# A change to a kernel

A Trainium2 kernel in raw Bass. Each change is traced through the code before it is run; then its result is given, and at the end why.

## The inputs

From the reference program:

~~~python
kernel_name = 'mk_perceiver_d2_seqx_r4_e1a62c'
~~~

The reference program's inputs, by name, type and shape:

~~~text
x: float32 [32, 32, 512]
ctx_512: float32 [32, 257, 128]
L0_xattn_Wq: float32 [2048, 512]
L0_xattn_w_kc_q: float32 [16, 128, 384]
L0_xattn_w_kc_kv: float32 [16, 128, 128]
L0_xattn_W_qr: float32 [16, 384, 64]
L0_xattn_W_kr: float32 [16, 128, 64]
L0_xattn_Wo: float32 [512, 2048]
L0_attn_Wq: float32 [512, 512]
L0_attn_bq: float32 [512]
L0_attn_Wk: float32 [512, 64]
L0_attn_bk: float32 [64]
L0_attn_Wv: float32 [512, 64]
L0_attn_bv: float32 [64]
L0_attn_Wo: float32 [512, 512]
L0_attn_bo: float32 [512]
L0_ffn_SU_ug: float32 [512]
L0_ffn_SU_dp: float32 [2048]
L0_ffn_Wscale_ug: float32 [4096]
L0_ffn_Wscale_dp: float32 [512]
L0_ffn_W_up: float32 [2048, 512]
L0_ffn_W_gate: float32 [2048, 512]
L0_ffn_W_down: float32 [512, 2048]
L1_xattn_Wq: float32 [2048, 512]
L1_xattn_w_kc_q: float32 [16, 128, 384]
L1_xattn_w_kc_kv: float32 [16, 128, 128]
L1_xattn_W_qr: float32 [16, 384, 64]
L1_xattn_W_kr: float32 [16, 128, 64]
L1_xattn_Wo: float32 [512, 2048]
L1_attn_w_qkv: float32 [512, 1536]
L1_attn_w_out: float32 [512, 512]
L1_attn_q_gamma: float32 [32]
L1_attn_k_gamma: float32 [32]
L1_ffn_gate_weight: float32 [32, 512]
L1_ffn_gate_up_proj: float32 [32, 384, 512]
L1_ffn_down_proj: float32 [32, 512, 192]
L1_ffn_layer_alpha: float32 []
~~~

## The kernel

This version passes the check below. Parts that the changes do not touch are left out, as marked.

~~~python
from contextlib import ExitStack
import numpy as np
import concourse.bass as bass
from concourse import mybir
ALU = mybir.AluOpType
ACT = mybir.ActivationFunctionType
F32 = mybir.dt.float32
F32R = mybir.dt.float32r
U32 = mybir.dt.uint32
AX_X = mybir.AxisListType.X
P = 128
BANK = 512
B, S, D = 32, 32, 512
TOK = B * S
NT = TOK // P
# ... lines 16 to 21 left out
AH, DH = 16, 32
# ... lines 23 to 43 left out
    def __init__(self, sem, base=0):
        self.sem, self.base = sem, base
# ... lines 46 to 48 left out
    def wait_ge(self, signal, n):
        value = signal.base + n
        if n > 0 and self.passed.get(id(signal.sem), 0) < value:
            self.e.wait_ge(signal.sem, value)
            self.passed[id(signal.sem)] = value
# ... lines 54 to 56 left out
    def take(self, name, total):
        if name not in self.sems:
            self.sems[name] = self.ctx.enter_context(self.nc.semaphore(f"s_{name}"))
        base = self.total.get(name, 0)
        self.total[name] = base + total
        return Signal(self.sems[name], base)
# ... lines 63 to 70 left out
class Shared:
# ... lines 72 to 75 left out
        banks = ctx.enter_context(nc.psum_tensor("banks", [P, 8, BANK], F32))
        self.psum = lambda first, n=1: banks[:, first:first + n, :].rearrange("p a n -> p (a n)")
# ... lines 78 to 86 left out
        take = self.signals.take
# ... lines 88 to 93 left out
        self.normed = take("normed", 0)
# ... lines 95 to 102 left out
    def statistics(self, dve, g):
# ... lines 104 to 108 left out
        dve.e.tensor_scalar(self.rstd[:, i:i + 1], self.moments[:, i, 1:2], 1e-5, None, ALU.add).then_inc(self.stat.sem, 1)
    def root(self, pool, g):
# ... lines 111 to 122 left out
    def normalise(self, dve, g, use):
# ... lines 124 to 126 left out
        dve.e.tensor_scalar(self.xn[use % 3][:], self.x[:, i, :], self.moments[:, i, 0:1], self.rstd[:, i:i + 1],
                            ALU.subtract, ALU.mult).then_inc(self.normed.sem, 1)
    def turn(self, pe, g, use, bank):
        pe.wait_ge(self.ident_landed, 16)
        pe.wait_ge(self.normed, g + 1)
# ... lines 132 to 137 left out
        self.sh, self.k, self.ap, self.src, self.n = sh, k, ap, src, n
# ... lines 139 to 145 left out
class Stage:
    def __init__(self, sh, number, left):
        self.sh, self.g0, self.left = sh, NT * number, left
        take = sh.signals.take
        self.rows = [sh.add_rows([(sh.turned, self.g0 + i + 1)]) for i in range(NT)]
        self.take = take
# ... lines 152 to 156 left out
    def root(self, pool, i):
# ... lines 158 to 168 left out
class LatentAttention(Stage):
# ... lines 170 to 172 left out
        self.after = None
# ... lines 174 to 180 left out
        sb, take, sh = self.sb, self.take, self.sh
# ... lines 182 to 188 left out
        self.pT = [tuple(sb(f"pT_{v}{i}", [P, LC, BANK], F32R) for v in ("hi", "lo")) for i in range(2)]
        self.kvs = [tuple(sb(f"kvs_{v}{i}", [P, LC, DC], F32R) for v in ("hi", "lo")) for i in range(2)]
# ... lines 191 to 235 left out
    def load_context(self, sp, b):
# ... lines 237 to 241 left out
        sp.e.dma_start(raw[:, LC, :], ctx[b, L - 1:L, :].to_broadcast([P, DC])).then_inc(landed.sem, 16)
    def pool_attention(self, pool):
# ... lines 244 to 246 left out
        for b in range(B + self.LAG_VALUES + BPT):
# ... lines 248 to 250 left out
            if 0 <= t < B:
                kv, (hi, lo) = self.kv[t % 5], self.kvs[t % 2]
                pool.wait_ge(self.mixed, t - 1)
                pool.e.tensor_copy(hi[:], kv[:, 0:LC, :]).then_inc(self.kv_split.sem, 1)
                pool.wait_ge(self.kv_split, 2 * t + 1)
                pool.e.tensor_tensor(lo[:], kv[:, 0:LC, :], hi[:], ALU.subtract).then_inc(self.kv_split.sem, 1)
# ... lines 257 to 261 left out
    def rotate_keys(self, pool, b):
# ... lines 263 to 268 left out
        pool.e.tensor_tensor(dst[:], raw[:], self.kcos[:], ALU.mult).then_inc(self.rope.sem, 1)
        if b:
            pool.wait_ge(self.rope, 5 * (b - 1) + 4)
        pool.e.tensor_tensor(rot[:, :, 0:hw], raw[:, :, hw:DC], self.ksin[:, :, 0:hw], ALU.mult).then_inc(self.rope.sem, 1)
        pool.e.tensor_tensor(rot[:, :, hw:DC], raw[:, :, 0:hw], self.ksin[:, :, hw:DC], ALU.mult).then_inc(self.rope.sem, 1)
        pool.wait_ge(self.rope, 5 * b + 3)
        pool.e.tensor_tensor(dst[:], dst[:], rot[:], ALU.add).then_inc(self.rope.sem, 1)
# ... lines 276 to 337 left out
    def mix(self, pe, b):
        if b == 0:
            pe.wait_ge(self.wn_set, self.FIRST - 1)
        pe.wait_ge(self.ctx_set, b)
        pe.wait_ge(self.pT_hi, 2 * b + 2)
        pe.wait_ge(self.pT_lo, 2 * b + 2)
        pe.wait_ge(self.kv_split, 2 * b + 2)
        accumulate(pe, self.c_bank, [p for c in range(LC) for p in parts(
            cut(self.kvs[b % 2], slice(None), c), cut(self.pT[b % 2], slice(None), c))]).then_inc(self.mixed.sem, 1)
# ... lines 347 to 390 left out
    def vector_attention(self, dve):
        self.queries_done(dve)
        for b in range(B + self.LAG_VALUES + BPT):
# ... lines 394 to 396 left out
            if 0 <= v < B:
                dve.wait_ge(self.mixed, v + 1)
                dve.e.tensor_scalar(self.of_batch(v), self.c_bank, self.kvT[v % 4][:, LC * P:LC * P + 1], None,
                                    ALU.add).then_inc(self.ctx_set.sem, 1)
            if 0 <= t < B:
                for c in range(LC):
                    hi, lo = cut(self.pT[t % 2], slice(None), c)
                    dve.wait_ge(self.pT_hi, 2 * t + c + 1)
                    dve.e.tensor_tensor(lo, self.t_bank[:, c * BANK:(c + 1) * BANK], hi, ALU.subtract).then_inc(self.pT_lo.sem, 1)
# ... lines 406 to 410 left out
            if o >= 0 and o % BPT == BPT - 1:
                i = o // BPT
                dve.wait_ge(self.projected, i + 1)
                dve.e.tensor_tensor(self.sh.x[:, i, :], self.sh.x[:, i, :], self.o_bank, ALU.add).then_inc(self.x_set.sem, 1)
                dve.wait_ge(self.x_set, i + 1)
                self.next_statistics(dve, i)
    def find_peak(self, dve, b):
# ... lines 418 to 425 left out
        dve.e.tensor_scalar(neg, mx, -1.0, 0.0, ALU.mult, ALU.min).then_inc(self.peak.sem, 1)
    def weigh(self, dve, b):
        dst, (sums, tail, rec) = self.prob[b % 3], (self.small[b % 4][:, n, :] for n in (2, 3, 4))
        dve.wait_ge(self.exped, 5 * b + 5)
        dve.e.tensor_tensor(sums, sums, tail, ALU.add).then_inc(self.weighed.sem, 1)
# ... lines 431 to 433 left out
        for r in range(4):
            dve.e.tensor_scalar(dst[:, r, :], dst[:, r, :], rec[:, r:r + 1], None, ALU.mult).then_inc(self.weighed.sem, 1)
class FoldedQueries(LatentAttention):
# ... lines 437 to 441 left out
            self.hT = tuple(sb(f"hT_{v}", [P, KD, TOK], F32R) for v in ("hi", "lo"))
            self.t1 = [sb(f"t1_{i}", [RR, XK]) for i in range(2)]
            self.t2 = [sb(f"t2_{i}", [P, DC]) for i in range(2)]
            self.mq = [tuple(sb(f"mq_{v}{i}", [P, KD * DC], F32R) for v in ("hi", "lo")) for i in range(2)]
# ... lines 446 to 461 left out
        use = self.small_use[n, h]
# ... lines 463 to 497 left out
        bank = self.small_bank(pe, 1, h)
# ... lines 499 to 503 left out
        bank = self.small_bank(pe, 2, h)
# ... lines 505 to 507 left out
        bank = self.small_bank(pe, 3, h)
# ... lines 509 to 543 left out
    def vector(self, dve):
# ... lines 545 to 550 left out
        for h in range(XH + 3):
# ... lines 552 to 567 left out
            if 0 <= f < XH:
                hi, lo = self.mq[f % 2]
                dve.wait_ge(self.mq_hi, f + 1)
                dve.e.tensor_tensor(lo[:], self.sh.psum(4 + self.small_use[3, f] % 2), hi[:], ALU.subtract).then_inc(self.mq_lo.sem, 1)
# ... lines 572 to 580 left out
class RotatedQueries(LatentAttention):
    def __init__(self, sh, name, number, left, arena, left_early):
# ... lines 583 to 586 left out
        with ExitStack() as part:
            sb, take = (lambda n, shape, dt=F32: self.sb(n, shape, dt, part)), self.take
            self.u = [sb(f"u{i}", [P, QC, DC]) for i in range(2)]
            self.qh = [tuple(sb(f"qh_{v}{i}", [P, BANK], F32R) for v in ("hi", "lo")) for i in range(2)]
            self.turn_part = [sb(f"turn_part{i}", [P, 2, BANK]) for i in range(2)]
            self.y = [sb(f"y{i}", [P, QC, BANK]) for i in range(3)]
            self.ws = [tuple(sb(f"ws_{v}{i}", [P, KD * XK + DCQ], F32R) for v in ("hi", "lo")) for i in range(2)]
            self.cosq, self.sinq = sb("cosq", [P, QC, P]), sb("sinq", [P, QC, P])
            self.hT = tuple(sb(f"hT_{v}", [P, KD, TOK], F32R) for v in ("hi", "lo"))
# ... lines 596 to 603 left out
        self.sin_set, self.cos_set = take("sin_set", 2 * n), take("cos_set", 2 * n)
# ... lines 605 to 627 left out
    def rows_early(self, dve, i):
        if i == 0:
            self.begin_early(dve)
            self.kcq_low(dve, 0)
            self.kcq_low(dve, 1)
        self.normalise(dve, i)
        if i:
            self.rows_lo(dve, i - 1)
# ... lines 636 to 665 left out
        accumulate(pe, self.sh.psum(self.ASK), [p for c in range(KD) for p in parts(
            cut(self.ws[h % 2], slice(None), slice(c * XK, (c + 1) * XK)), self.tokens(c, t))]).then_inc(self.asked.sem, 1)
    def fold_u(self, pe, h):
        bank = self.sh.psum(self.SMALL)
# ... lines 670 to 678 left out
    def widen(self, pe, k):
        h, t = self.units[k]
        if k >= 2:
            pe.wait_ge(self.sin_set, 2 * (k - 1))
            pe.wait_ge(self.cos_set, 2 * (k - 1))
# ... lines 684 to 771 left out
    def table(self, ap, n):
        return ap.rearrange("p c (i n) -> p c i n", i=1).to_broadcast([P, n, BANK // P, P])
    def by_tile(self, ap, n):
        return ap.rearrange("p (c i n) -> p c i n", c=n, n=P)
    def rotate(self, dve, k):
# ... lines 777 to 779 left out
        for c in range(2):
            dve.e.tensor_tensor(self.by_tile(self.turn_part[k % 2][:, 1 - c, :], 1), self.by_tile(self.wide(k, c), 1),
                                self.table(self.sinq[:, c:c + 1], 1), ALU.mult).then_inc(self.sin_set.sem, 1)
        dve.wait_ge(self.narrowed, k - 2)
        for c, m in ((0, 2), (2, 1)):
# ... lines 785 to 788 left out
            dve.e.tensor_tensor(self.by_tile(out, m), self.by_tile(self.wide(k, c, m), m),
                                self.table(self.cosq[:, c:c + m], m), ALU.mult).then_inc(self.cos_set.sem, 1)
    def query_lo(self, dve, k):
        hi, lo = self.qh[k % 2]
        dve.wait_ge(self.qh_hi, k + 1)
        dve.e.tensor_tensor(lo[:], self.sh.psum(self.ASK), hi[:], ALU.subtract).then_inc(self.qh_lo.sem, 1)
# ... lines 795 to 799 left out
    def gpsimd(self, pool):
        self.begin(pool)
        for k in range(len(self.units)):
# ... lines 803 to 805 left out
            pool.e.tensor_tensor(self.by_tile(buf[:], 1), self.by_tile(buf[:], 1), self.table(self.sinq[:, 2:3], 1),
                                 ALU.mult).then_inc(self.rest_sin.sem, 1)
            pool.wait_ge(self.sin_set, 2 * k + 2)
            pool.wait_ge(self.cos_set, 2 * k + 1)
            pool.e.tensor_tensor(y[:, 0:2], y[:, 0:2], self.turn_part[k % 2][:],
                                 ALU.add).then_inc(self.pair_set.sem, 1)
            pool.wait_ge(self.rest_sin, k + 1)
            pool.wait_ge(self.cos_set, 2 * k + 2)
            pool.e.tensor_tensor(y[:, 2], y[:, 2], buf[:], ALU.add).then_inc(self.rest_set.sem, 1)
# ... lines 815 to 822 left out
class SelfAttention(Stage):
    def __init__(self, sh, name, number, left, arena, groups, normed, left_early):
        super().__init__(sh, number, left)
        self.name, self.groups, self.normed, self.left_early = name, groups, normed, left_early
        self.tpg, self.kw, self.vw = AT // groups, groups * P, groups * P if normed else groups * DH
        kw, vw, take = self.kw, self.vw, self.take
        def sb(n, shape, dt=F32):
            return arena.enter_context(sh.nc.sbuf_tensor(f"{name}_{n}", shape, dt))
        def row_buffers(n):
            return [tuple(sb(f"hT_{v}{i}", [P, KD, P], F32R) for v in ("hi", "lo")) for i in n]
        def tables():
            self.mask = sb("mask", [P, S])
            if normed:
                self.cosg, self.sing = sb("cosg", [P, 2, DH]), sb("sing", [P, 2, DH])
                self.gam = sb("gam", [P, 4, DH])
# ... lines 838 to 842 left out
        self.w_q, self.w_k, self.w_v = (tuple(sb(f"{key}_{v}", [P, KD, n], F32R) for v in ("hi", "lo"))
                                        for key, n in (("wq", D), ("wk", kw), ("wv", vw)))
        if not normed:
            tables()
        if normed:
            self.sq, self.part_c, self.part_s = ([sb(f"{key}{w}", [P, *shape]) for w in range(2)] for key, shape in (
                ("sq", (D,)), ("part_c", (AH, DH)), ("part_s", (AH, DH))))
        self.hT += row_buffers(range(2, 3))
        self.qkv = [[sb(f"{key}{i}", [P, n]) for i in range(3)] for key, n in (("qn", D), ("kn", kw), ("vn", vw))]
        self.qTb = [sb(f"qTb{i}", [P, AT, P]) for i in range(2)]
        self.pr = [sb(f"pr{i}", [P, AH, S]) for i in range(2)]
# ... lines 854 to 856 left out
        self.tiny = sb("tiny", [P, NT, 8, AH])
        if normed:
            tables()
        self.n_tabs = 9 if normed else 5
# ... lines 861 to 865 left out
        self.tabs_set = take("tabs_set", 2 if normed else 0)
        self.qkv_made = take("qkv_made", 3 * NT)
        if normed:
            self.squared, self.copied = take("squared", 2 * NT), take("copied", 2 * NT)
# ... lines 870 to 876 stand in the diff
        self.qT_set = take("qT_set", NT)
        self.kbd_act, self.kbd_dve = take("kbd_act", 2 * NT), take("kbd_dve", 2 * NT)
        self.vbd_act, self.vbd_dve = take("vbd_act", 8 * NT), take("vbd_dve", 8 * NT)
        self.scored = take("attn_scored", NT)
# ... lines 881 to 883 left out
        self.o_turned = take("pT_hi", NT)
        self.p_turned, self.pT_set = take("p_turned", NT), take("pT_set", NT)
        self.mixed, self.o_set = take("attn_mixed", NT), take("o_set", NT)
        self.projected, self.x_added = take("attn_projected", NT), take("attn_x", NT)
# ... lines 888 to 894 stand in the diff
        self.w = [sh.add_weights(sh.d[f"{name}_{key}"], KD * n, free) for key, n, free in (
            ("wq", D, [(self.w_hi, 1), (self.w_lo, 1)]), ("wk", kw, [(self.w_hi, 2), (self.wk_lo, 1)]),
            ("wv", vw, [(self.w_hi, 3), (self.w_lo, 2)]), ("wo", D, [(self.projected, NT)]))]
        self.w_o = self.w[3].ap[:, 0:KD * D].rearrange("p (k n) -> p k n", k=KD)
# ... lines 899 to 908 left out
                self.turn_use["q", i - 2] = len(self.turn_use)
                self.turn_use["k", i - 2] = len(self.turn_use)
            if 0 <= i - 4 < NT:
                self.turn_use["p", i - 4] = len(self.turn_use)
# ... lines 913 to 922 stand in the diff
        if use:
            kind, n = self.bank7[use - 1]
            if kind == "turn":
                pe.wait_ge(self.h_hi, n + 1)
# ... lines 927 to 932 left out
        use = self.turn_use[what, i]
# ... lines 934 to 942 left out
    def mix_bank(self, what, i):
        return self.sh.psum(5 + self.mix_use[what, i] % 2)
    def mix_free(self, pe, what, i):
        use = self.mix_use[what, i]
# ... lines 947 to 951 left out
                pe.wait_ge(self.o_set, n + 1)
    def q_ready(self, eng, which, i):
        if not self.normed:
            eng.wait_ge(self.qkv_set, 3 * i + which + 1)
# ... lines 956 to 962 stand in the diff
    def turn_early(self, pe, i):
        self.begin_early(pe)
        self.turn_input(pe, i)
    def halves_hi(self, act):
# ... lines 967 to 988 left out
    def sync(self, sp):
# ... lines 990 to 994 left out
        if self.normed:
            for n, g in enumerate(("gq", "gq_roll", "gk", "gk_roll")):
                sp.e.dma_start(self.gam[:, n, :], d[g].to_broadcast([P, DH])).then_inc(self.tabs.sem, 16)
            for n in range(2):
                sp.e.dma_start(self.cosg[:, n, :], d["acos"]).then_inc(self.tabs.sem, 16)
                sp.e.dma_start(self.sing[:, n, :], d["asin"]).then_inc(self.tabs.sem, 16)
        else:
            for key, tile in self.bias.items():
                sp.e.dma_start(tile[:], d[f"{self.name}_{key}"].to_broadcast(list(tile.shape))).then_inc(self.tabs.sem, 16)
        self.w[3].load(sp)
    def tensor(self, pe):
        for i in range(NT + 2):
            if i < NT:
                self.project(pe, i)
            if 0 < i < NT - 1:
# ... lines 1010 to 1023 stand in the diff
            if 0 <= i - 5 < NT:
                self.project_out(pe, i - 5)
# ... lines 1026 to 1044 stand in the diff
        self.turn_values(pe, NT - 1)
        self.after.turn_early(pe, last + 2)
        self.after.ask_early(pe, last + 2)
        self.project_out(pe, NT - 1)
        self.after.transform_early(pe, last + 2)
# ... lines 1050 to 1052 left out
    def project(self, pe, i):
        pe.wait_ge(self.h_hi, i + 1)
        pe.wait_ge(self.h_lo, i + 1)
        for which, (w_, n) in enumerate(((self.w_q, D), (self.w_k, self.kw), (self.w_v, self.vw))):
            pe.wait_ge(self.w_hi, which + 1)
            if which == 1:
                pe.wait_ge(self.wk_lo, 1)
            else:
                pe.wait_ge(self.w_lo, which // 2 + 1)
            if i:
                if not self.normed:
                    pe.wait_ge(self.qkv_set, 3 * (i - 1) + which + 1)
# ... lines 1065 to 1071 stand in the diff
    def spread(self, pe, i):
        for which, what, n, turned in ((0, "q", AT, self.q_turned), (1, "k", self.groups, self.k_turned)):
            bank, src = self.turn_bank(what, i), self.qkv[which][i % 3]
            self.turn_free(pe, what, i)
            self.q_ready(pe, which, i)
# ... lines 1077 to 1080 left out
        bank, qt, kb = self.mix_bank("scores", i), self.qTb[i % 2], self.kbd[i % 2]
# ... lines 1082 to 1090 left out
    def turn_weights(self, pe, i):
        bank, src = self.turn_bank("p", i), self.pr[i % 2]
        self.turn_free(pe, "p", i)
        pe.wait_ge(self.exped, i + 1)
        for t in range(AT):
            ins = pe.e.transpose(bank[:, t * P:(t + 1) * P], src[:, t * HPT:(t + 1) * HPT, :], self.sh.ident[:])
        ins.then_inc(self.p_turned.sem, 1)
    def mix(self, pe, i):
        bank, vb, pt = self.mix_bank("values", i), self.vbd[i % 3], self.pTb[i % 2]
        self.mix_free(pe, "values", i)
        pe.wait_ge(self.vbd_act, 8 * i + 8)
        pe.wait_ge(self.vbd_dve, 8 * i + 8)
        pe.wait_ge(self.pT_set, i + 1)
        for b in range(BPT):
            for t in range(AT):
                ins = pe.e.matmul(bank[b * S:(b + 1) * S, t * P:(t + 1) * P], pt[:, t, b * S:(b + 1) * S],
                                  vb[:, b, t // self.tpg, :], start=True, stop=True)
        ins.then_inc(self.mixed.sem, 1)
    def turn_values(self, pe, i):
        bank = self.mix_bank("values", i)
        pe.wait_ge(self.weighed, i + 1)
        for t in range(AT):
            ins = pe.e.transpose(bank[:, t * P:(t + 1) * P], self.on[:, t * P:(t + 1) * P], self.sh.ident[:])
        ins.then_inc(self.o_turned.sem, 1)
# ... lines 1115 to 1119 left out
                                         for t in range(AT)]).then_inc(self.projected.sem, 1)
    def scalar(self, act):
        self.begin(act)
        for i in range(NT + 5):
            if i < NT and self.normed:
# ... lines 1125 to 1144 stand in the diff
    def by_batch(self, ap):
        return ap.rearrange("p k (b s) -> p k b s", s=S)
    def input_hi(self, act, i):
        self.turned(act, i)
        act.wait_ge(self.qkv_made, 3 * (i - 2))
        act.e.copy(self.by_batch(self.hT[i % 3][0][:]),
                   self.sh.psum(7).rearrange("p (k s b) -> p k b s", k=KD, s=S)).then_inc(self.h_hi.sem, 1)
    def square(self, act, i):
        for w in range(2):
            act.wait_ge(self.qkv_made, 3 * i + w + 1)
# ... lines 1155 to 1157 left out
            act.wait_ge((self.q_turned, self.k_turned)[w], i - 2)
            act.e.copy(self.qkv[w][i % 3][:], self.sh.psum(w)).then_inc(self.copied.sem, 1)
        act.wait_ge(self.qkv_made, 3 * i + 3)
        act.wait_ge(self.vbd_act, 8 * (i - 2))
        act.wait_ge(self.vbd_dve, 8 * (i - 2))
        act.e.copy(self.qkv[2][i % 3][:], self.sh.psum(2)).then_inc(self.v_set.sem, 1)
    def keep_weights(self, act, i):
        act.wait_ge(self.p_turned, i + 1)
        act.wait_ge(self.mixed, i - 1)
        act.e.copy(self.pTb[i % 2][:].rearrange("p t n -> p (t n)"), self.turn_bank("p", i)).then_inc(self.pT_set.sem, 1)
    def keep_values(self, act, i):
        act.wait_ge(self.o_turned, i + 1)
        act.wait_ge(self.projected, i - 1)
        act.e.copy(self.oTb[i % 2][:].rearrange("p t (s b) -> p t b s", s=S),
                   self.mix_bank("values", i).rearrange("p (t b s) -> p t b s", t=AT, s=S)).then_inc(self.o_set.sem, 1)
    def spread_keys(self, act, i):
        act.wait_ge(self.q_turned, i + 1)
        act.wait_ge(self.scored, i - 1)
        act.e.copy(self.qTb[i % 2][:].rearrange("p t n -> p (t n)"), self.turn_bank("q", i)).then_inc(self.qT_set.sem, 1)
        act.wait_ge(self.k_turned, i + 1)
        act.wait_ge(self.cleared, 5)
        for j in range(1, HPT, 2):
            act.e.copy(*self.key_block(i, j)).then_inc(self.kbd_act.sem, 1)
# ... lines 1181 to 1186 left out
    def key_block(self, i, j):
        rows = slice(j * DH, (j + 1) * DH)
        src = self.turn_bank("k", i)[rows, 0:self.groups * P].rearrange("p (t b s) -> p t b s", t=self.groups, s=S)
        return self.kbd[i % 2][rows, :, :, j * S:(j + 1) * S], src
    def value_block(self, i, b, j):
        src = self.qkv[2][i % 3][b * S:(b + 1) * S, :].rearrange("p (t j d) -> p t j d", t=self.groups, d=DH)
        return self.vbd[i % 3][j * S:(j + 1) * S, b, :, j * DH:(j + 1) * DH], src[:, :, j if self.normed else 0, :]
    def vector(self, dve):
        self.begin(dve)
        if self.normed:
            dve.wait_ge(self.tabs, 16 * self.n_tabs)
            dve.e.tensor_tensor(self.cosg[:], self.cosg[:], self.gam[:, 0::2, :], ALU.mult).then_inc(self.tabs_set.sem, 1)
            dve.e.tensor_tensor(self.sing[:], self.sing[:], self.gam[:, 1::2, :], ALU.mult).then_inc(self.tabs_set.sem, 1)
        for i in range(NT + 2):
# ... lines 1201 to 1216 stand in the diff
            if 0 <= i - 3 < NT:
# ... lines 1218 to 1230 stand in the diff
        self.keep_mixed(dve, NT - 1)
        self.add_output(dve, NT - 2)
        self.after.rows_early(dve, last + 2)
        self.add_output(dve, NT - 1)
    def sum_weights(self, dve, i):
        dve.wait_ge(self.exped, i + 1)
        dve.e.tensor_reduce(self.tiny[:, i, 5, :], self.pr[i % 2][:], AX_X, ALU.add).then_inc(self.summed.sem, 1)
        dve.wait_ge(self.summed, 2 * i + 1)
        dve.e.reciprocal(self.tiny[:, i, 6, :], self.tiny[:, i, 5, :]).then_inc(self.summed.sem, 1)
    def add_output(self, dve, i):
        dve.wait_ge(self.projected, i + 1)
        dve.e.tensor_tensor(self.sh.x[:, i, :], self.sh.x[:, i, :], self.sh.psum(7), ALU.add).then_inc(self.x_added.sem, 1)
        dve.wait_ge(self.x_done, i + 1)
        self.next_statistics(dve, i)
    def input_lo(self, dve, i):
        hi, lo = self.hT[i % 3]
        dve.wait_ge(self.h_hi, i + 1)
        dve.e.tensor_tensor(self.by_batch(lo[:]), self.sh.psum(7).rearrange("p (k s b) -> p k b s", k=KD, s=S),
                            self.by_batch(hi[:]), ALU.subtract).then_inc(self.h_lo.sem, 1)
    def add_biases(self, dve, i):
        dve.wait_ge(self.tabs, 16 * self.n_tabs)
        for which, (key, n) in enumerate((("bq", D), ("bk", self.kw), ("bv", self.vw))):
            dve.wait_ge(self.qkv_made, 3 * i + which + 1)
            if which < 2:
                dve.wait_ge((self.q_turned, self.k_turned)[which], i - 2)
# ... lines 1256 to 1258 left out
            dve.e.tensor_tensor(self.qkv[which][i % 3][:], self.sh.psum(which)[:, 0:n], self.bias[key][:],
                                ALU.add).then_inc(self.qkv_set.sem, 1)
    def heads(self, ap):
        return ap.rearrange("p (h d) -> p h d", d=DH)
    def norm_sums(self, dve, i):
        for w in range(2):
            dve.wait_ge(self.squared, 2 * i + w + 1)
            dve.e.tensor_reduce(self.tiny[:, i, w, :], self.heads(self.sq[w][:]), AX_X, ALU.add).then_inc(self.norm_sum.sem, 1)
        dve.wait_ge(self.norm_sum, 3 * i + 2)
        sums = self.tiny[:, i, 0:2, :]
# ... lines 1269 to 1293 stand in the diff
        dve.wait_ge(self.cleared, 5)
        for j in range(0, HPT, 2):
            dve.e.tensor_copy(*self.key_block(i, j)).then_inc(self.kbd_dve.sem, 1)
        self.q_ready(dve, 2, i)
# ... lines 1298 to 1301 left out
    def of_heads(self, ap):
        return ap.rearrange("p (h o) -> p h o", o=1).to_broadcast([P, AH, S])
    def mask_scores(self, dve, i):
        dst, mx = self.pr[i % 2], self.tiny[:, i, 4, :]
# ... lines 1306 to 1308 left out
        dve.e.tensor_tensor(dst[:], self.mix_bank("scores", i).rearrange("p (h s) -> p h s", s=S),
                            self.mask[:].rearrange("p (o s) -> p o s", o=1).to_broadcast([P, AH, S]),
                            ALU.add).then_inc(self.masked.sem, 1)
        dve.wait_ge(self.masked, 2 * i + 1)
        dve.e.tensor_reduce(mx, dst[:], AX_X, ALU.max).then_inc(self.masked.sem, 1)
        if self.normed:
            dve.wait_ge(self.masked, 2 * i + 2)
            dve.e.tensor_tensor(dst[:], dst[:], self.of_heads(mx), ALU.subtract).then_inc(self.shifted.sem, 1)
    def keep_mixed(self, dve, i):
        dve.wait_ge(self.mixed, i + 1)
        dve.wait_ge(self.summed, 2 * i + 2)
        dve.wait_ge(self.o_turned, i)
        dve.e.tensor_tensor(self.heads(self.on[:]), self.heads(self.mix_bank("values", i)), self.of_heads(self.tiny[:, i, 6, :]),
                            ALU.mult).then_inc(self.weighed.sem, 1)
    def gpsimd(self, pool):
        self.begin(pool)
# ... lines 1325 to 1330 stand in the diff
            s = i - 3
            if 0 <= s < NT:
                pr = self.pr[s % 2]
                if not self.normed:
                    pool.wait_ge(self.masked, 2 * s + 2)
                    pool.e.tensor_tensor(pr[:], pr[:], self.of_heads(self.tiny[:, s, 4, :]),
                                         ALU.subtract).then_inc(self.shifted.sem, 1)
            o = i - 5
            if 0 <= o < NT:
                if not self.normed:
                    pool.wait_ge(self.x_added, o + 1)
# ... lines 1342 to 1358 stand in the diff
        self.name, self.left_early, self.left_turning = name, left_early, left_turning
        self.after = None
        take = self.take
        def sb(n, shape, dt=F32):
# ... lines 1363 to 1370 left out
        self.ug = [tuple(sb(f"ug_{v}{i}", [P, KD * P], F32R) for v in ("hi", "lo")) for i in range(3)]
        self.sg = [sb(f"sg{i}", [P, TOK]) for i in range(2)]
        self.hT = tuple(sb(f"hT_{v}", [P, KD, TOK], F32R) for v in ("hi", "lo"))
# ... lines 1374 to 1396 left out
    def butterfly_ops(self, src, dst, stride):
        n = src.shape[1]
        return [(dst[:, at + (stride if op == ALU.subtract else 0), :], src[:, at, :], src[:, at + stride, :], op)
                for at in range(n) if not at & stride for op in (ALU.add, ALU.subtract)]
# ... lines 1401 to 1412 left out
    def rows_early(self, dve, i):
        for t in self.EARLY.get(i - 1, ()):
            self.scale_rows(dve, t)
        for t in self.EARLY.get(i, ()):
            self.normalise(dve, t)
        for t in self.EARLY.get(i - 2, ()):
            self.sum_rows(dve, t)
        for t in self.EARLY.get(i - 2, ()):
            self.rows_lo(dve, t)
# ... lines 1422 to 1434 left out
    def sync(self, sp):
# ... lines 1436 to 1439 left out
        sp.e.dma_start(self.ws_down[:], d["ws_down"].to_broadcast([P, D])).then_inc(self.tabs.sem, 16)
# ... lines 1441 to 1473 left out
    def widen_and_down(self, pe):
# ... lines 1475 to 1494 left out
        for i in range(NT):
# ... lines 1496 to 1498 left out
            if i:
                self.after.turn_early(pe, i - 1)
# ... lines 1501 to 1535 left out
    def vector(self, dve):
# ... lines 1537 to 1544 left out
        dve.e.tensor_tensor(self.su[:], self.ws_up[:], self.su_dp[:], ALU.mult).then_inc(self.scaled.sem, 1)
# ... lines 1546 to 1548 left out
        for a in range(FC):
# ... lines 1550 to 1554 left out
            dve.e.scalar_tensor_tensor(out=self.z[:, a, :], in0=self.unit(2 * a + 1), scalar=self.su[:, a:a + 1],
                                       in1=self.sg[a % 2][:], op0=ALU.mult, op1=ALU.mult).then_inc(self.z_set.sem, 1)
            done = self.sum_down(dve, done, 1, self.down_dve)
        for i in range(NT):
            if i:
                self.after.rows_early(dve, i - 1)
            dve.wait_ge(self.downed, i + 1)
            dve.e.tensor_tensor(self.moved, self.sh.psum(i), self.ws_down[:], ALU.mult).then_inc(self.x_moved.sem, 1)
            dve.wait_ge(self.x_moved, 2 * i + 1)
            dve.e.tensor_tensor(self.sh.x[:, i, :], self.sh.x[:, i, :], self.moved, ALU.add).then_inc(self.x_moved.sem, 1)
            dve.wait_ge(self.x_moved, 2 * i + 2)
            self.next_statistics(dve, i)
    def scale_rows(self, dve, i):
        scale = self.su_ug[:].rearrange("p (k o) -> p k o", o=1).to_broadcast([P, KD, P])
# ... lines 1569 to 1571 left out
        dve.e.tensor_tensor(self.hs[i % 2], self.sh.psum(i % 2).rearrange("p (k n) -> p k n", k=KD), scale,
                            ALU.mult).then_inc(self.h_scaled.sem, 1)
    def sum_rows(self, dve, i):
        rows, half, e, n = self.sums[i % 2], self.half, dve.e, 4 * i
        dve.wait_ge(self.h_kept, i + 1)
        e.tensor_tensor(half[:, 0::2, :], rows[:, 0::2, :], rows[:, 1::2, :], ALU.add).then_inc(self.h_summed.sem, 1)
        e.tensor_tensor(half[:, 1::2, :], rows[:, 0::2, :], rows[:, 1::2, :], ALU.subtract).then_inc(self.h_summed.sem, 1)
        dve.wait_ge(self.h_summed, n + 2)
        e.tensor_tensor(rows[:, 0:2, :], half[:, 0:2, :], half[:, 2:4, :], ALU.add).then_inc(self.h_summed.sem, 1)
# ... lines 1581 to 1599 left out
    def gpsimd(self, pool):
# ... lines 1601 to 1608 left out
        self.after.halves_pool(pool)
        for i in range(NT):
            self.next_root(pool, i)
    def split_up_lo(self, pool, n):
        hi, lo = self.ug[n % 3]
        pool.wait_ge(self.ug_hi, n + 1)
        pool.e.tensor_tensor(lo[:], self.ug_source(n), hi[:], ALU.subtract).then_inc(self.ug_lo.sem, 1)
class Experts(Stage):
# ... lines 1617 to 1621 left out
    NW, NX, NY, AHEAD = 6, 6, 3, 5
# ... lines 1623 to 1627 left out
        take, n = self.take, self.BLOCKS
# ... lines 1629 to 1641 left out
        self.steps, self.before = sb("steps", [P, TOPK]), sb("before", [P, P])
# ... lines 1643 to 1651 left out
        self.blocks, self.first, self.last = sb("blocks", [P, 1]), sb("first", [P, 1]), sb("last", [P, 1])
# ... lines 1653 to 1692 left out
        self.both, self.stored = take("downed", NT), take("cosq_landed", 16 * NT)
# ... lines 1694 to 1707 left out
    def sync(self, sp):
        d = self.sh.d
        x_done, _ = self.left[0]
        sp.e.dma_start(self.sums[1][:, :], d["nothing"]).then_inc(self.x_kept.sem, 16)
# ... lines 1712 to 1716 left out
        sp.e.dma_start(self.alpha[:], d["alpha"].to_broadcast([P, 1])).then_inc(self.tabs.sem, 16)
# ... lines 1718 to 1754 left out
    def lay_counts(self, sp, j):
# ... lines 1756 to 1761 left out
        sp.e.dma_start(self.laid[n % self.NLIM][:], self.counts[bass.ds(e, 1), :].to_broadcast([P, TOK])).then_inc(
            self.laid_in[n % self.NLIM].sem, 16)
    def keep_normed(self, sp, i):
        sp.wait_ge(self.sh.normed, self.g0 + i + 1)
# ... lines 1766 to 1775 left out
    def rows_early(self, dve, i):
        for t in self.EARLY.get(i, ()):
            self.begin_early(dve)
            self.norm_rows(dve, t)
        if i == 10:
            dve.wait_ge(self.tabs, 16 * 10)
            dve.e.tensor_scalar(self.member[:, :, NE:P], self.tri[:, 0:NT * (P - NE)].rearrange("p (i n) -> p i n", i=NT), 0.0,
                                None, ALU.mult).then_inc(self.early_clear.sem, 1)
            dve.e.tensor_scalar(self.same[:, :, 0:1].rearrange("p i o -> p (i o)"), self.places[:, 0:NT], 0.0, None,
                                ALU.mult).then_inc(self.early_clear.sem, 1)
            dve.e.tensor_scalar(self.lane[:], self.places[:, 0:1], -0.5, None, ALU.add).then_inc(self.lane_set.sem, 1)
        if i == 11:
            self.choose(dve, 0)
        if i == 12:
            self.weigh(dve, 0)
# ... lines 1791 to 1806 left out
    def tensor(self, pe):
# ... lines 1808 to 1819 left out
        slot, last = None, None
        for j in range(self.BLOCKS + 1):
            if j < self.BLOCKS:
                last, slot = slot, pe.e.value_load(self.slot_i[0:1, j:j + 1], min_val=0, max_val=self.NW - 1)
                self.hidden(pe, j, slot)
            else:
                last = slot
# ... lines 1827 to 1834 left out
    def turn_tile(self, pe, i):
        self.begin_early(pe)
        pe.wait_ge(self.sh.normed, self.g0 + i + 1)
# ... lines 1838 to 1905 left out
        sh = self.sh
# ... lines 1907 to 1962 left out
    def vector(self, dve):
        sh = self.sh
# ... lines 1965 to 1973 left out
        for j in range(self.BLOCKS + 1):
            if j < self.BLOCKS:
# ... lines 1976 to 1978 left out
                dve.e.scalar_tensor_tensor(out=self.z[j % 2][:], in0=self.gu_bank(j)[:, EI:2 * EI], scalar=self.share[:, j:j + 1],
                                           in1=self.sg[j % 2][:], op0=ALU.mult, op1=ALU.mult).then_inc(self.z_made.sem, 1)
# ... lines 1981 to 1988 left out
        for i in range(NT):
            dve.wait_ge(self.even_back[i], 16)
            dve.e.tensor_tensor(sh.x[:, i, :], sh.x[:, i, :], self.h[:, i, :], ALU.add).then_inc(self.both.sem, 1)
# ... lines 1992 to 1994 left out
    def find_row(self, dve, j):
        found, half, spare = self.found[:, j:j + 1], self.row_f[:, j:j + 1], self.spare[:, j:j + 1]
        dve.wait_ge(self.seen, j + 1)
        dve.e.tensor_scalar(half, found, float(TOK), 0.5, ALU.add, ALU.mult).then_inc(self.row_set.sem, 1)
        dve.e.tensor_scalar(spare, found, float(TOK) - 1.0, self.lane[:, 0:1], ALU.is_ge, ALU.mult).then_inc(self.row_set.sem, 1)
        dve.wait_ge(self.row_set, 4 * j + 2)
        dve.e.tensor_tensor(half, half, spare, ALU.add).then_inc(self.row_set.sem, 1)
        dve.wait_ge(self.row_set, 4 * j + 3)
        dve.e.tensor_copy(self.row[:, j:j + 1], half).then_inc(self.row_set.sem, 1)
    def find_share(self, dve, j):
# ... lines 2005 to 2007 left out
        dve.e.tensor_tensor(self.picked[:], self.is_who[:], self.xg[j % self.NX][:, D:D + NE], ALU.mult).then_inc(self.share_set.sem, 1)
        dve.wait_ge(self.share_set, 3 * j + 2)
        dve.e.tensor_reduce(self.share[:, j:j + 1], self.picked[:], AX_X, ALU.add).then_inc(self.share_set.sem, 1)
        dve.wait_ge(self.share_set, 3 * j + 3)
    def norm_rows(self, dve, i):
        dve.wait_ge(self.sh.rstd_set, self.g0 + i + 1)
        dve.e.tensor_scalar(self.h[:, i, :], self.sh.x[:, i, :], self.sh.moments[:, i, 0:1], self.sh.rstd[:, i:i + 1],
                            ALU.subtract, ALU.mult).then_inc(self.sh.normed.sem, 1)
    def make_plan(self, dve):
# ... lines 2017 to 2034 left out
        e.scalar_tensor_tensor(out=self.limit[:], in0=self.sh.psum(5)[:, 0:self.COLS], scalar=-float(P), in1=self.places[:],
                               op0=ALU.mult, op1=ALU.add).then_inc(self.planned.sem, 1)
# ... lines 2037 to 2043 left out
        e.scalar_tensor_tensor(out=self.fresh_i[:], in0=self.limit[0:1, :], scalar=1.0, in1=self.more[:], op0=ALU.is_lt,
                               op1=ALU.mult).then_inc(self.planned.sem, 1)
# ... lines 2046 to 2100 left out
    def gpsimd(self, pool):
# ... lines 2102 to 2109 left out
        for j in range(self.BLOCKS):
# ... lines 2111 to 2114 left out
            pool.e.indirect_dma_start(self.sums[j % 2][:, :], bass.IndirectOffsetOnAxis(ap=self.row[:, j:j + 1], axis=0),
                                      self.y[j % self.NY][:], None, compute_op=ALU.add).then_inc(self.added[j % 2].sem, 16)
# ... lines 2117 to 2126 left out
        sh = Shared(nc, ctx, d)
# ... lines 2128 to 2134 left out
        first.after = stage(SelfAttention, "L0a", KVH, False, first.mixed_all)
        first.after.after = stage(HadamardFfn, "L0f", first.after.projected_all, first.after.turned_all)
        second = first.after.after.after = stage(RotatedQueries, "L1x", first.after.after.widened)
        second.after = stage(SelfAttention, "L1a", AT, True, second.mixed_all)
        second.after.after = stage(Experts, "L1f", out, second.after.projected_all)
# ... lines 2140 to 2219 left out
def layout(i):
# ... lines 2221 to 2235 left out
        both = np.concatenate([i[g + "w_kc_kv"], wo_t], 2).reshape(XH // OUT_HEADS, OUT_HEADS, P, OUT_PACK)
# ... lines 2237 to 2266 left out
    qkv = i[a + "w_qkv"]
# ... lines 2268 to 2301 left out
~~~

## The check

Each version is built for the chip and then run in the instruction-level simulator with its race detector on. The run must end, and the outputs must be finite and agree with the reference within bounds. A version can fail by a data race, a semaphore race, a deadlock, NaN or inf, wrong values, a read of memory that it has not written, or a refusal by the build. The simulator fills memory that was never written with NaN and refuses most reads of bytes that still belong to an earlier tile.

## Change 1, to the kernel above

~~~diff
--- before.py
+++ after.py
@@ -870,7 +870,7 @@
             self.v_set = take("v_set", NT)
             self.norm_sum, self.norm_root = take("norm_sum", 3 * NT), take("norm_root", NT)
             self.turned_dve, self.turned_pool = take("turned_dve", 4 * NT), take("turned_pool", 4 * NT)
-            self.qk_set = take("qk_set", 2 * NT)
+            self.cos_set = take("qk_set", 2 * NT)
         else:
             self.qkv_set = take("qkv_set", 3 * NT)
         self.q_turned, self.k_turned = take("q_turned", NT), take("k_turned", NT)
@@ -888,7 +888,7 @@
         self.x_biased = take("x_biased", 0 if normed else NT)
         self.x_done = self.x_added if normed else self.x_biased
         self.ends = [(self.x_done, NT)]
-        self.projected_all = [(self.qkv_made, 3 * NT), (self.copied, 2 * NT), (self.v_set, NT), (self.qk_set, 2 * NT)] if normed else [
+        self.projected_all = [(self.qkv_made, 3 * NT), (self.copied, 2 * NT), (self.v_set, NT), (self.turned_dve, 4 * NT)] if normed else [
             (self.qkv_made, 3 * NT), (self.qkv_set, 3 * NT)]
         self.turned_all = [(self.pT_set, NT)]
         self.after = None
@@ -913,10 +913,10 @@
         self.turn_order = list(self.turn_use)
         self.mix_use = {}
         for i in range(NT + 5):
+            if 0 <= i - 5 < NT:
+                self.mix_use["values", i - 5] = len(self.mix_use)
             if 0 <= i - 3 < NT:
                 self.mix_use["scores", i - 3] = len(self.mix_use)
-            if 0 <= i - 5 < NT:
-                self.mix_use["values", i - 5] = len(self.mix_use)
         self.mix_order = list(self.mix_use)
     def bank7_free(self, pe, what, i):
         use = self.bank7.index((what, i))
@@ -956,7 +956,7 @@
         elif which == 2:
             eng.wait_ge(self.v_set, i + 1)
         else:
-            eng.wait_ge(self.qk_set, 2 * i + which + 1)
+            eng.wait_ge(self.turned_dve, 4 * i + 2 * which + 2)
     def begin_early(self, eng):
         for signal, n in self.left_early:
             eng.wait_ge(signal, n)
@@ -1010,14 +1010,14 @@
                 self.turn_input(pe, i + 1)
             if i == 1:
                 self.begin(pe)
+            if 0 <= i - 5 < NT:
+                self.mix(pe, i - 5)
             if 0 <= i - 3 < NT:
                 self.score(pe, i - 3)
             if 0 <= i - 5 < NT:
-                self.mix(pe, i - 5)
+                self.turn_values(pe, i - 5)
             if 0 <= i - 2 < NT:
                 self.spread(pe, i - 2)
-            if 0 <= i - 5 < NT:
-                self.turn_values(pe, i - 5)
             if 0 <= i - 4 < NT:
                 self.turn_weights(pe, i - 4)
             self.after.turn_early(pe, i)
@@ -1026,19 +1026,19 @@
             self.after.ask_early(pe, i)
             self.after.transform_early(pe, i)
         last = NT + 2
+        self.mix(pe, NT - 3)
         self.score(pe, NT - 1)
-        self.mix(pe, NT - 3)
+        self.turn_values(pe, NT - 3)
         self.turn_weights(pe, NT - 2)
         self.after.turn_early(pe, last)
         self.mix(pe, NT - 2)
-        self.turn_values(pe, NT - 3)
-        self.turn_weights(pe, NT - 1)
         self.after.ask_early(pe, last)
         self.project_out(pe, NT - 3)
         self.after.transform_early(pe, last)
+        self.turn_values(pe, NT - 2)
+        self.turn_weights(pe, NT - 1)
         self.after.turn_early(pe, last + 1)
         self.mix(pe, NT - 1)
-        self.turn_values(pe, NT - 2)
         self.after.ask_early(pe, last + 1)
         self.project_out(pe, NT - 2)
         self.after.transform_early(pe, last + 1)
@@ -1065,7 +1065,7 @@
                 elif which == 2:
                     pe.wait_ge(self.v_set, i)
                 else:
-                    pe.wait_ge(self.copied, 2 * (i - 1) + which + 1)
+                    pe.wait_ge(self.cos_set, 2 * (i - 1) + which + 1)
             accumulate(pe, self.sh.psum(which)[:, 0:n], [p for k in range(KD) for p in parts(
                 cut(self.hT[i % 3], slice(None), k, slice(None)),
                 cut(w_, slice(None), k, slice(None)))]).then_inc(self.qkv_made.sem, 1)
@@ -1125,20 +1125,16 @@
                 self.square(act, i)
             if 0 < i < NT - 1:
                 self.input_hi(act, i + 1)
+            if 0 <= i - 5 < NT:
+                self.keep_values(act, i - 5)
+            if 0 <= i - 2 < NT:
+                self.spread_keys(act, i - 2)
             if 0 <= i - 3 < NT:
                 act.wait_ge(self.shifted, i - 2)
                 pr = self.pr[(i - 3) % 2]
                 act.e.activation(pr[:], pr[:], ACT.Exp, scale=float(DH) ** -0.5).then_inc(self.exped.sem, 1)
-            if 0 <= i - 2 < NT:
-                self.spread_keys(act, i - 2)
-            if 0 <= i - 5 < NT - 3:
-                self.keep_values(act, i - 5)
-            if 0 <= i - 4 < NT - 1:
+            if 0 <= i - 4 < NT:
                 self.keep_weights(act, i - 4)
-            if i >= NT + 2:
-                self.keep_values(act, i - 5)
-            if i == NT + 2:
-                self.keep_weights(act, NT - 1)
             if 0 <= i - 2 < NT:
                 self.spread_values(act, i - 2)
             self.after.keep_early(act, i)
@@ -1201,16 +1197,19 @@
             if i < NT:
                 if self.normed:
                     self.norm_sums(dve, i)
+                    self.turn_cosines(dve, i)
                 else:
                     self.add_biases(dve, i)
             if 0 < i < NT - 1:
                 self.input_lo(dve, i + 1)
+            if 0 <= i - 5 < NT:
+                self.keep_mixed(dve, i - 5)
             if 0 <= i - 3 < NT:
                 self.mask_scores(dve, i - 3)
-            if 0 <= i - 5 < NT:
-                self.keep_mixed(dve, i - 5)
             if 0 <= i - 2 < NT:
                 self.spread_dve(dve, i - 2)
+            if i < NT and self.normed:
+                self.turn_and_norm(dve, i)
             if i + 2 < NT:
                 self.normalise(dve, i + 2)
             self.after.rows_early(dve, i)
@@ -1218,13 +1217,11 @@
                 self.sum_weights(dve, i - 3)
             if 0 <= i - 5 < NT:
                 self.add_output(dve, i - 5)
-            if i < NT and self.normed:
-                self.norm_and_turn(dve, i)
         last = NT + 2
+        self.keep_mixed(dve, NT - 3)
         self.mask_scores(dve, NT - 1)
+        self.after.rows_early(dve, last)
         self.sum_weights(dve, NT - 1)
-        self.keep_mixed(dve, NT - 3)
-        self.after.rows_early(dve, last)
         self.keep_mixed(dve, NT - 2)
         self.add_output(dve, NT - 3)
         self.after.rows_early(dve, last + 1)
@@ -1269,25 +1266,24 @@
         dve.e.tensor_scalar(sums, sums, 1.0 / DH, 1e-6, ALU.mult, ALU.add).then_inc(self.norm_sum.sem, 1)
     def across(self, ap):
         return ap.rearrange("p (o d) -> p o d", o=1).to_broadcast([P, AH, ap.shape[-1]])
-    def norm_and_turn(self, dve, i):
+    def turn_cosines(self, dve, i):
         for w in range(2):
-            q = self.heads(self.qkv[w][i % 3][:])
-            root = self.tiny[:, i, 2 + w, :].rearrange("p (h o) -> p h o", o=1).to_broadcast([P, AH, DH])
-            dve.wait_ge(self.norm_root, i + 1)
             dve.wait_ge(self.copied, 2 * i + w + 1)
-            dve.e.tensor_tensor(q, q, root, ALU.mult).then_inc(self.turned_dve.sem, 1)
-        for w in range(2):
-            dve.wait_ge(self.turned_dve, 4 * i + w + 1)
             dve.wait_ge(self.tabs_set, 2)
             if i:
-                dve.wait_ge(self.qk_set, 2 * (i - 1) + w + 1)
-            dve.e.tensor_tensor(self.part_c[w][:], self.heads(self.qkv[w][i % 3][:]), self.across(self.cosg[:, w, :]),
-                                ALU.mult).then_inc(self.turned_dve.sem, 1)
+                dve.wait_ge(self.turned_dve, 4 * (i - 1) + 2 * w + 2)
+            dve.e.tensor_tensor(self.part_c[w][:], self.heads(self.sh.psum(w)), self.across(self.cosg[:, w, :]),
+                                ALU.mult).then_inc(self.cos_set.sem, 1)
+    def turn_and_norm(self, dve, i):
         for w in range(2):
-            dve.wait_ge(self.turned_dve, 4 * i + 2 + w + 1)
+            root = self.tiny[:, i, 2 + w, :].rearrange("p (h o) -> p h o", o=1).to_broadcast([P, AH, DH])
+            dve.wait_ge(self.cos_set, 2 * i + w + 1)
             dve.wait_ge(self.turned_pool, 4 * i + 2 * w + 2)
-            dve.e.tensor_tensor(self.heads(self.qkv[w][i % 3][:]), self.part_c[w][:], self.part_s[w][:],
-                                ALU.add).then_inc(self.qk_set.sem, 1)
+            dve.e.tensor_tensor(self.part_c[w][:], self.part_c[w][:], self.part_s[w][:], ALU.add).then_inc(self.turned_dve.sem, 1)
+            dve.wait_ge(self.norm_root, i + 1)
+            dve.wait_ge(self.turned_dve, 4 * i + 2 * w + 1)
+            dve.wait_ge((self.q_turned, self.k_turned)[w], i - 2)
+            dve.e.tensor_tensor(self.heads(self.qkv[w][i % 3][:]), self.part_c[w][:], root, ALU.mult).then_inc(self.turned_dve.sem, 1)
     def spread_dve(self, dve, i):
         dve.wait_ge(self.k_turned, i + 1)
         dve.wait_ge(self.scored, i - 1)
@@ -1325,6 +1321,16 @@
         pool.e.memset(self.vbd[2][:], 0.0).then_inc(self.cleared.sem, 1)
         for i in range(NT + 5):
             if i < NT and self.normed:
+                hd = DH // 2
+                for w in range(2):
+                    q = self.heads(self.qkv[w][i % 3][:])
+                    pool.wait_ge(self.copied, 2 * i + w + 1)
+                    pool.wait_ge(self.tabs_set, 2)
+                    if i:
+                        pool.wait_ge(self.turned_dve, 4 * (i - 1) + 2 * w + 1)
+                    for lo, hi in ((0, hd), (hd, 0)):
+                        pool.e.tensor_tensor(self.part_s[w][:, :, lo:lo + hd], q[:, :, hi:hi + hd],
+                                             self.across(self.sing[:, w, lo:lo + hd]), ALU.mult).then_inc(self.turned_pool.sem, 1)
                 half = self.sh.power[:].rearrange("p (o h) -> p o h", o=1).to_broadcast([P, 2, AH])
                 pool.wait_ge(self.norm_sum, 3 * i + 3)
                 pool.e.tensor_tensor(self.tiny[:, i, 2:4, :], self.tiny[:, i, 0:2, :], half, ALU.pow).then_inc(self.norm_root.sem, 1)
@@ -1342,17 +1348,6 @@
                     pool.e.tensor_tensor(self.sh.x[:, o, :], self.sh.x[:, o, :], self.bias["bo"][:],
                                          ALU.add).then_inc(self.x_biased.sem, 1)
                 self.next_root(pool, o)
-            if i < NT and self.normed:
-                hd = DH // 2
-                for w in range(2):
-                    q = self.heads(self.qkv[w][i % 3][:])
-                    pool.wait_ge(self.turned_dve, 4 * i + w + 1)
-                    pool.wait_ge(self.tabs_set, 2)
-                    if i:
-                        pool.wait_ge(self.qk_set, 2 * (i - 1) + w + 1)
-                    for lo, hi in ((0, hd), (hd, 0)):
-                        pool.e.tensor_tensor(self.part_s[w][:, :, lo:lo + hd], q[:, :, hi:hi + hd],
-                                             self.across(self.sing[:, w, lo:lo + hd]), ALU.mult).then_inc(self.turned_pool.sem, 1)
 class HadamardFfn(Stage):
     def __init__(self, sh, name, number, left, arena, left_early, left_turning):
         super().__init__(sh, number, left)
~~~

### Trace

1. Hunks in order.
- 870: `qk_set` becomes `cos_set`, same semaphore, total 2·NT.
- 888: `projected_all` ends on `turned_dve` at 4·NT instead of `qk_set`.
- 913: `mix_use` puts "values" i-5 before "scores" i-3; banks 5 and 6.
- 956: `q_ready` waits `turned_dve` ≥ 4i+2·which+2.
- 1010, 1026: PE order becomes mix, score, turn_values, spread, turn_weights; tail reordered.
- 1065: `project` guards banks 0 and 1 with `cos_set` instead of `copied`.
- 1125: ACT order becomes square, input_hi, keep_values(i-5), spread_keys(i-2), exp(i-3), keep_weights(i-4).
- 1201, 1218: DVE order becomes norm_sums, turn_cosines, input_lo, keep_mixed, mask_scores, spread_dve, turn_and_norm; tail reordered.
- 1269: `turn_cosines` reads `psum(w)` into `part_c`; `turn_and_norm` adds `part_s`, multiplies by the root, writes `qkv[w][i % 3]`.
- 1325, 1342: the Pool sine block moves up and waits `copied` and `turned_dve`.

2. Counts. NT = 1024/128 = 8. `cos_set` gets 2 per tile, total 16. `turned_dve` gets add and mult for w=0, then for w=1: values 4i+1 to 4i+4, total 32. `q_ready` waits 4i+2 (q) and 4i+4 (k), which are the mults. Each of these semaphores has one incrementing engine, and the Trainium skill (PSUM — Partial Sum Buffer) gives the Vector, Scalar and GpSimd queues as strict FIFO, so each count names one instruction.

3. Banks 0 and 1, read side. Can the DVE read of `psum(w)` meet an ACT read of the same bank? `turn_cosines` waits `copied` ≥ 2i+w+1, raised by `act.e.copy(self.qkv[w][i % 3][:], self.sh.psum(w))`. That copy follows `qkv_made` ≥ 3i+w+1. The squaring lines 1155 to 1157 are left out; they precede the copy on ACT's queue. The DVE read comes after ACT's copy completes. One PSUM input on the Vector engine is legal.

4. Banks 0 and 1, write side. `project(i)` waits `cos_set` ≥ 2(i-1)+which+1: i=1 gives 1 and 2, i=7 gives 13 and 14. These are the DVE reads of tile i-1, each behind `copied`, so both readers have finished. After the stage, `projected_all` holds `turned_dve` ≥ 32, and that mult follows `cos_set` ≥ 16.

5. `part_c`, `part_s`, `qkv`. The `part_c[w]` write for tile i waits 4(i-1)+2w+2, the mult that last read it. The add waits `cos_set` 2i+w+1 and `turned_pool` 4i+2w+2. Pool's `part_s[w]` write waits 4(i-1)+2w+1, the add that read it. Pool reads `qkv[w][i % 3]` after `copied`; the DVE overwrites it after `turned_dve` 4i+2w+1, the add, which followed both Pool reads. ACT's later copy into the slot waits `q_turned`/`k_turned` i-2, and spread(i-3) followed `q_ready`. Every reuse has its wait.

6. Arithmetic. Before: root·q, then rotate. After: rotate, then multiply by root. The root is one value per partition and head and the rotation stays inside a head, so only rounding differs.

7. Mix banks with the new `mix_use`. Order: s0=0, s1=1, then i=5: v0=2, s2=3; i=6: v1=4, s3=5; up to i=10: v5=12, s7=13; v6=14, v7=15. Bank is 5 + use % 2. In steady state values use bank 5 and scores bank 6, and v7 takes bank 6. Use n waits for use n-2. The printed branch is `o_set` ≥ n+1; lines 947 to 950, with the scores branch, are left out. mix(1) needs keep_values(0); score(2) follows s1; v0 follows s0. PE issue order (mix(5), score(7), mix(6), mix(7)) matches `mix_order`.

8. Deadlock, steady trip i=6. PE: mix(1) needs `o_set` ≥ 1 (ACT trip 5), `pT_set` ≥ 2 (keep_weights(1), ACT trip 5), `vbd` of tile 1 (trip 3). turn_values(1) needs `weighed` ≥ 2 from keep_mixed(1) in DVE trip 6. Ahead of it on DVE: norm_sums(6), turn_cosines(6), input_lo(7), needing square(6) and input_hi(7), which need project(6) and turn_input(7), both ahead of mix on PE. keep_mixed(1) needs `mixed` ≥ 2, `summed` ≥ 4 (trip 4), `o_turned` ≥ 1. ACT keep_values(1) needs turn_values(1) and `projected` ≥ 0. spread(4) needs turn_and_norm(4), trip 4. turn_weights(2) needs exp(2), ACT trip 5. All of these point backwards.

9. project(i+1) waits turn_cosines(i), early in DVE trip i. turn_and_norm(6) needs Pool's sine and root of trip 6; ahead on Pool is next_root(0) of trip 5, fed by add_output(0) in DVE trip 5. The Pool sine block needs square(6) and turn_and_norm(5). No cycle forms.

10. ACT reorder. spread_keys(i-2) waits `scored` ≥ i-3, that is score(i-4), earlier. exp(i-3) now follows spread_keys(i-2), which needs spread(i-2). spread's `turn_free` is left out; the `turn_use` order q, k, p per trip still matches PE's spread then turn_weights, and earlier uses are emptied by spread_keys(i-3), spread_dve(i-3), keep_weights(i-5) and, within the trip, spread_keys(i-2) or spread_dve(i-2), none of which waits on exp(i-3). In the unnormed stage exp waits Pool's shift, behind mask_scores(i-3), behind keep_mixed(i-5): all reachable.

11. Tail. ACT trip 10: keep_values(5), exp(7), keep_weights(6), keep_early(10). Trip 11: keep_values(6), keep_weights(7). Trip 12: keep_values(7). PE: mix(5), score(7), turn_values(5), turn_weights(6), turn_early(10), mix(6), project_out(5), turn_values(6), turn_weights(7), mix(7). mix(6) needs `o_set` ≥ 6 and `pT_set` ≥ 7, both ACT trip 10. turn_values(6) needs keep_mixed(6), which on DVE follows rows_early(10) and sum_weights(7), needing exp(7). keep_values(6) needs `projected` ≥ 5, given in PE trip 9. mix(7) needs keep_weights(7), after keep_values(6), after turn_values(6), which is ahead of mix(7) on PE. The tail resolves on the printed lines.

12. Early hooks. rows_early(10) now precedes sum_weights(7). In `HadamardFfn.rows_early` it depends among other things on `EARLY`, on statistics and on `turn_early`, `transform_early` and `keep_early` calls, in `Experts.rows_early` on `EARLY` and on statistics; `EARLY` and most bodies are left out. `left_early` of HadamardFfn is `projected_all` of the unnormed stage, unchanged; Experts' `begin_early` now waits `turned_dve` ≥ 32, reached in DVE trip 7, earlier in the trip than before. A `begin_early` on DVE before trip 7 would have blocked in the passing version equally on `qk_set` ≥ 16, produced at the end of trip 7.

13. Bank collisions on 5 and 6. keep_mixed(i) reads the values bank after `mixed`; turn_values writes it after `weighed`; keep_values reads after `o_turned`; the next mix waits `o_set`. `on` is rewritten after `o_turned` ≥ i. `oTb` waits `projected` ≥ i-1; `pTb` waits `mixed` ≥ i-1. The `pr` guards of mask_scores (1306 to 1308) are left out; turn_weights(i-5) lies a trip earlier on PE.

14. Weighing. No printed line leaves an access unordered or closes a cycle. The riskiest new access is the DVE read of `self.sh.psum(w)` in `turn_cosines`, closed before by `dve.wait_ge(self.copied, 2 * i + w + 1)` and after by `pe.wait_ge(self.cos_set, 2 * (i - 1) + which + 1)`. The remaining risk lies in the unprinted early hooks. The forecast is a pass.

Verdict before the run: it passes the check (chance of passing: 84 in 100).

### Result

The version passed the check. It also gave the right result on a Trainium2 chip.

## Why change 1 passed

A near version failed with a data race:

~~~text
PsumBankConflict: PSUM bank conflict (core 0): DVE READ(banks) and the earlier Activation READ(banks) both use PSUM bank 1, partitions 0-31, and nothing orders them: the earlier instruction is Activation instruction #982 and engine DVE is only synchronized with Activation instructions through #981.
Prior Instruction I-20486 : ACT TensorCopy out=[dt.float32@L1a_kn0_set:[[512, 128], [1, 512]]] in=[dt.float32@banks_set+512:[[4096, 128], [1, 512]]]  update:S[s_copied]++1
[cut]
~~~

From that version to this one:

~~~diff
--- before.py
+++ after.py
@@ -1066,5 +1066,4 @@
                     pe.wait_ge(self.v_set, i)
                 else:
-                    pe.wait_ge(self.copied, 2 * (i - 1) + which + 1)
                     pe.wait_ge(self.cos_set, 2 * (i - 1) + which + 1)
             accumulate(pe, self.sh.psum(which)[:, 0:n], [p for k in range(KD) for p in parts(
@@ -1270,5 +1269,5 @@
     def turn_cosines(self, dve, i):
         for w in range(2):
-            dve.wait_ge(self.qkv_made, 3 * i + w + 1)
+            dve.wait_ge(self.copied, 2 * i + w + 1)
             dve.wait_ge(self.tabs_set, 2)
             if i:
~~~

The change gives banks 0 and 1 a second reader. In `square`, ACT runs `act.e.copy(self.qkv[w][i % 3][:], self.sh.psum(w))`; the new `turn_cosines` reads `self.heads(self.sh.psum(w))` on DVE. The rule comes from the Trainium skill (PSUM — Partial Sum Buffer): two engines on one bank × quadrant at once collide, reads against reads included. The line that keeps it right is `dve.wait_ge(self.copied, 2 * i + w + 1)`, raised by that copy on completion.

The near version waited `qkv_made` ≥ 3i+w+1 there. That orders DVE behind the matmul, not behind ACT. The message names the ACT side: the copy into `L1a_kn0` from bank 1 (offset 512), raising `s_copied`, so w=1. DVE was synchronized with ACT through #981 only, and the copy is #982. That fits `norm_sums` waiting `squared` ≥ 2i+2, likely the instruction just before the copy; this also covers the w=0 copy, which is why bank 0 is not reported. The DVE instruction is cut from the message; it is likely the w=1 multiply of `turn_cosines`. Message and skill page agree. The near version on a chip: not run.

With the `copied` wait, `cos_set` implies the copy has finished, so `pe.wait_ge(self.cos_set, 2 * (i - 1) + which + 1)` alone guards the next projection, and PE's `copied` wait could go.

The trace in hindsight. Step 3 decided it: it asked whether the DVE read of `psum(w)` could meet ACT's read and closed on the `copied` wait, the line the near version lacked. Step 4 closed the write side through `cos_set`. 

Steps 3, 7, 10, 12 and 13 rested partly on left-out lines: the squaring, the scores branch of `mix_free`, `turn_free`, `EARLY` with the early hooks, and the `pr` guards. The run settles these: no deadlock in the reordered loops or tails, no race reported on banks 5 and 6, and values within bounds after the root moved behind the rotation.

To carry over. When a change makes the Vector engine read a PSUM bank × quadrant that the Scalar engine also reads, check that one reader waits on the other's completion and not only on the matmul, and that the next matmul into it waits on one or more signals that together cover both.
